# A change to a kernel

A Trainium2 kernel in raw Bass. Each change is traced through the code before it is run; then its result is given, and at the end why.

## The inputs

From the reference program:

~~~python
kernel_name = 'mk_decoder_preln_d2_seqx_r8_af3dd3'
~~~

The reference program's inputs, by name, type and shape:

~~~text
x: float32 [4, 512, 128]
ctx_1024: float32 [4, 77, 128]
fside_BxSxS2_0: float32 [4, 512, 77]
L0_attn_w_in: float32 [384, 128]
L0_attn_b_in: float32 [384]
L0_attn_w_out: float32 [128, 128]
L0_attn_b_out: float32 [128]
L0_xattn_Wq: float32 [128, 128]
L0_xattn_bq: float32 [128]
L0_xattn_Wk: float32 [128, 128]
L0_xattn_bk: float32 [128]
L0_xattn_Wv: float32 [128, 128]
L0_xattn_bv: float32 [128]
L0_xattn_beta_risk: float32 []
L0_xattn_beta_prio: float32 []
L0_xattn_beta_impl: float32 []
L0_ffn_gate_w: float32 [16, 128]
L0_ffn_w_gate: float32 [16, 128, 64]
L0_ffn_w_up: float32 [16, 128, 64]
L0_ffn_w_down: float32 [16, 64, 128]
L0_ffn_ws_gate: float32 [128, 64]
L0_ffn_ws_up: float32 [128, 64]
L0_ffn_ws_down: float32 [64, 128]
L1_attn_q_w: float32 [128, 128]
L1_attn_q_b: float32 [128]
L1_attn_k_w: float32 [128, 128]
L1_attn_k_b: float32 [128]
L1_attn_v_w: float32 [128, 128]
L1_attn_v_b: float32 [128]
L1_attn_conv_w: float32 [128, 1, 3]
L1_attn_conv_b: float32 [128]
L1_attn_out_w: float32 [128, 128]
L1_attn_out_b: float32 [128]
L1_xattn_gamma_media: float32 [128]
L1_xattn_beta_media: float32 [128]
L1_xattn_gamma_lat: float32 [128]
L1_xattn_beta_lat: float32 [128]
L1_xattn_Wq: float32 [128, 1024]
L1_xattn_bq: float32 [1024]
L1_xattn_Wkv: float32 [128, 2048]
L1_xattn_bkv: float32 [2048]
L1_xattn_Wo: float32 [1024, 128]
L1_xattn_bo: float32 [128]
L1_ffn_gate_weight: float32 [32, 128]
L1_ffn_e_score_correction_bias: float32 [32]
L1_ffn_experts_gate_up: float32 [32, 128, 128]
L1_ffn_experts_down: float32 [32, 128, 64]
L1_ffn_shared_gate_w: float32 [128, 128]
L1_ffn_shared_up_w: float32 [128, 128]
L1_ffn_shared_down_w: float32 [128, 128]
~~~

## The kernel

This version passes the check below. Parts that the changes do not touch are left out, as marked.

~~~python
from contextlib import ExitStack
import numpy as np
import concourse.bass as bass
from concourse import mybir
F32 = mybir.dt.float32
F32R = mybir.dt.float32r
BF16 = mybir.dt.bfloat16
ACT = mybir.ActivationFunctionType
ALU = mybir.AluOpType
AX_X = mybir.AxisListType.X
P = 128
B = 4
# ... lines 13 to 24 left out
BF16_ONE = 0x3F80
PARTS = 3
TERMS_Q = [0, 0, 0, 1, 1, 2]
TERMS_K = [0, 1, 2, 0, 1, 0]
KROWS = 96
SLOT_E = 33
ROUTE_ROWS = PARTS * SLOT_E
COLS = {}
_n = 0
for _name, _w in [("a_qkv", 3 * D), ("a_out", D), ("b_q", D), ("b_k", D), ("b_v", D), ("c_gate", 16),
                  ("c_gu", 9 * 2 * D), ("c_down", 9 * D), ("d_q", D), ("d_k", D), ("d_v", D), ("d_out", D),
                  ("e_q", XH * D), ("e_k", XH * D), ("e_vT", XH * D), ("e_o", XH * D), ("f_gate", 32),
                  ("f_gu", 17 * 2 * D), ("f_down", 17 * D)]:
    COLS[_name] = (_n, _n + _w)
    _n += _w
W_COLS = _n
COL = {}
for _name, _w in [("a_bq", 1), ("a_bk", 1), ("a_bv", 1), ("b_bq", 1), ("b_bk", 1), ("d_bq", 1), ("d_bk", 1),
                  ("conv_w", 3), ("conv_b", 1), ("g_lat", 1), ("b_lat", 1), ("g_med", 1), ("b_med", 1),
                  ("e_bo", 1), ("e_bq", XH), ("e_bk", XH), ("e_bv", XH)]:
    COL[_name] = (sum(w for _, w in COL.values()), _w)
N_COL = sum(w for _, w in COL.values())
ROW = {}
for _name, _w in [("a_bo", D), ("b_bv", D), ("d_bv", D), ("d_bo", D), ("g_lat", D), ("b_lat", D),
                  ("g_med", D), ("b_med", D), ("e_score", 32), ("betas", 3)]:
    ROW[_name] = (sum(w for _, w in ROW.values()), _w)
N_ROW = sum(w for _, w in ROW.values())
class Memory:
    def __init__(self, nc, ctx, prefix):
        self.nc, self.ctx, self.prefix = nc, ctx, prefix
    def sb(self, name, shape, dt=F32):
        return self.ctx.enter_context(self.nc.sbuf_tensor(self.prefix + name, shape, dt))
    def sem(self, name):
        return self.ctx.enter_context(self.nc.semaphore(self.prefix + name))
STAGE_SEMS = 55
SEM_SETS = [range(256 - 2 * STAGE_SEMS, 256 - STAGE_SEMS), range(256 - STAGE_SEMS, 256)]
class Stage(Memory):
    def __init__(self, nc, ctx, prefix, k):
        super().__init__(nc, ctx, prefix)
        self.ids = iter(SEM_SETS[k.stage % 2])
        self.last_set = SEM_SETS[(k.stage + 1) % 2] if k.stage else None
        k.stage += 1
    def sem(self, name):
        return self.ctx.enter_context(self.nc.semaphore(self.prefix + name, next(self.ids)))
    def clear_last(self, pool):
        if self.last_set:
            pool.sem_clear(self.last_set)
class Kept:
    pass
def wait_apart(eng, k, sem, value):
    eng.wait_ge(sem, value)
    eng.sem_inc(k.passed, 1)
def col(k, name, i=0, rows=P):
    at = COL[name][0] + i
    return k.cols[0:rows, at:at + 1]
def row(k, name, rows=P):
    at, w = ROW[name]
    return k.rows[0:rows, at:at + w]
def weight(k, name):
    a, b = COLS[name]
    return k.w[:, a:b]
class Norm:
    def __init__(self, m, name, batches=B, tiles=QT, rows=P):
        self.tiles, self.rows = tiles, rows
        n = batches * tiles
        self.stats = m.sb(name + "_stats", [P, n, 6])
        self.mv = m.sb(name + "_mean_var", [P, n, 2])
        self.var_eps = m.sb(name + "_var_eps", [P, n])
        self.rstd = m.sb(name + "_rstd", [P, n])
        self.minus_mean = m.sb(name + "_minus_mean", [P, n])
        self.shift = m.sb(name + "_shift", [P, n])
        self.out = m.sb(name + "_normed", [P, n, D])
        self.stats_done = m.sem(name + "_stats_done")
        self.aggregated = m.sem(name + "_aggregated")
        self.var_ready = m.sem(name + "_var_ready")
        self.rstd_ready = m.sem(name + "_rstd_ready")
        self.shift_ready = m.sem(name + "_shift_ready")
        self.ready = m.sem(name + "_ready")
        self.scalar_ready = m.sem(name + "_scalar_ready")
    def wait_ready(self, eng, b):
# ... lines 105 to 121 stand in the diff
def norm_rstd(pool, k, n, b):
    r, at = n.rows, slice(b * n.tiles, (b + 1) * n.tiles)
    pool.wait_ge(n.var_ready, b + 1)
    pool.tensor_tensor(n.rstd[0:r, at], n.var_eps[0:r, at], k.minus_half[0:r, 0:n.tiles],
                       ALU.pow).then_inc(n.rstd_ready, 1)
    if n.tiles > 1:
        pool.wait_ge(n.rstd_ready, b + 1)
        pool.tensor_tensor(n.shift[0:r, at], n.minus_mean[0:r, at], n.rstd[0:r, at],
                           ALU.mult).then_inc(n.shift_ready, 1)
def scalar_tiles(n):
    return n.tiles - n.tiles // 2
def norm_scalar(act, n, x):
    for b in range(B):
        act.wait_ge(n.shift_ready, b + 1)
        for t in range(b * n.tiles + scalar_tiles(n), (b + 1) * n.tiles):
            last = act.activation(n.out[:, t, :], x[:, t, :], ACT.Identity, bias=n.shift[:, t:t + 1],
                                  scale=n.rstd[:, t:t + 1])
        last.then_inc(n.scalar_ready, 1)
def norm_apply(dve, n, x, b):
    r = n.rows
    dve.wait_ge(n.rstd_ready, b + 1)
    for t in range(b * n.tiles, b * n.tiles + scalar_tiles(n)):
# ... lines 144 to 154 stand in the diff
    for q in range(QT):
        last = pe.transpose(k.ps[:, bank, q * P:(q + 1) * P], src[:, b * QT + q, :], k.ident[:, :])
    return last
RING = 4
PARTS_RING = 6
class Split:
    def __init__(self, m):
        self.full = m.sb("split_full", [P, RING, S])
        self.rest = m.sb("split_rest", [P, RING, S])
        self.parts = m.sb("split_parts", [P, PARTS_RING, PARTS, S], BF16)
        self.full_ready = m.sem("split_full_ready")
        self.high_ready = m.sem("split_high_ready")
        self.rest_ready = m.sem("split_rest_ready")
        self.mid_ready = m.sem("split_mid_ready")
        self.low_ready = m.sem("split_low_ready")
def split_scalar(act, s, widths, stored):
    for i in range(2 * B + 1):
        if i < 2 * B:
            w = widths[i % 2]
            act.wait_ge(s.full_ready, i + 1)
            if i >= PARTS_RING:
                act.wait_ge(stored[(i - PARTS_RING) // 2], 32)
            act.copy(s.parts[:, i % PARTS_RING, 0, 0:w], s.full[:, i % RING, 0:w]).then_inc(s.high_ready, 1)
        if i >= 1:
            j, w = i - 1, widths[(i - 1) % 2]
            act.wait_ge(s.rest_ready, j + 1)
            act.copy(s.parts[:, j % PARTS_RING, 1, 0:w], s.rest[:, j % RING, 0:w]).then_inc(s.mid_ready, 1)
def split_vector(dve, s, widths, make_full):
    for i in range(2 * B + 3):
        if i < 2 * B:
            if i >= RING:
                dve.wait_ge(s.rest_ready, i - RING + 1)
            make_full(i, s.full[:, i % RING, 0:widths[i % 2]]).then_inc(s.full_ready, 1)
        if 1 <= i <= 2 * B:
            j, w = i - 1, widths[(i - 1) % 2]
            dve.wait_ge(s.high_ready, j + 1)
            if j >= RING:
                dve.wait_ge(s.low_ready, j - RING + 1)
            dve.tensor_tensor(s.rest[:, j % RING, 0:w], s.full[:, j % RING, 0:w], s.parts[:, j % PARTS_RING, 0, 0:w],
                              ALU.subtract).then_inc(s.rest_ready, 1)
        if i >= 3:
            j, w = i - 3, widths[(i - 3) % 2]
            dve.wait_ge(s.mid_ready, j + 1)
            dve.tensor_tensor(s.parts[:, j % PARTS_RING, 2, 0:w], s.rest[:, j % RING, 0:w], s.parts[:, j % PARTS_RING, 1, 0:w],
                              ALU.subtract).then_inc(s.low_ready, 1)
def store_parts(sp, k, s, b, widths, stored):
    for i in (0, 1):
        sp.wait_ge(s.low_ready, 2 * b + i + 1)
        w = widths[i]
        sp.dma_start(k.scratch[i, b, :, :, 0:w].rearrange("c p t -> p c t"),
                     s.parts[:, (2 * b + i) % PARTS_RING, :, 0:w]).then_inc(stored[b], 16)
def load_stacks(sp, k, b, widths, stored, signal):
    sp.wait_ge(stored[b], 32)
    for term in range(len(TERMS_Q)):
        at = slice(HD * term, HD * (term + 1))
        for i, (stack, parts) in enumerate(((k.q_stack, TERMS_Q), (k.k_stack, TERMS_K))):
            w = widths[i]
            sp.dma_start(stack[at, b % 2, :, 0:w],
                         k.scratch[i, b, parts[term], :, 0:w].rearrange("(h d) t -> d h t", d=HD)
                         ).then_inc(signal, 16)
STACK_LOADED = 16 * 2 * len(TERMS_Q)
def load_weights(sp, k, name, lo, hi):
    sp.dma_start(k.w[:, lo:hi], k.w_dram[:, lo:hi]).then_inc(k.w_loaded[name], 16)
def attn0_project(nc, k):
    with ExitStack() as ctx:
        m = Stage(nc, ctx, "a_", k)
        n = Norm(m, "norm")
        s = Split(m)
        xT = n.out[:, :, :].rearrange("p (b q) d -> p b (q d)", b=B)
        in_psum, xT_ready = m.sem("x_in_psum"), m.sem("xT_ready")
        q_done, k_done, v_done = m.sem("q_done"), m.sem("k_done"), m.sem("v_done")
        ctx_done, ctx_copied, zeroed = m.sem("ctx_done"), m.sem("ctx_copied"), m.sem("zeroed")
        block = ctx.enter_context(nc.Block())
        scale = float(HD) ** -0.5
        wa = weight(k, "a_qkv")
        @block.sync
        def _(sp):
            x_dram = k.x_dram.rearrange("b (q p) d -> p (b q) d", p=P)
            for b in range(B):
                sp.dma_start(k.x[:, b * QT:(b + 1) * QT, :], x_dram[:, b * QT:(b + 1) * QT, :]
                             ).then_inc(k.x_loaded[b], 16)
            sp.dma_start(k.ident[:, :], k.ident_dram).then_inc(k.small_loaded, 16)
            sp.dma_start(k.cols[:, :], k.cols_dram).then_inc(k.small_loaded, 16)
            sp.dma_start(k.rows[:, :], k.rows_dram.partition_broadcast(P)).then_inc(k.small_loaded, 16)
            sp.dma_start(k.ctxT[:, :], k.ctxT_dram).then_inc(k.small_loaded, 16)
            load_weights(sp, k, "ab", 0, COLS["c_gate"][0])
            for b in range(B):
                store_parts(sp, k, s, b, (S, S), k.a_stored)
                if b == 0:
                    sp.wait_ge(zeroed, 2)
                    load_stacks(sp, k, 0, (S, S), k.a_stored, k.a_loaded[0])
        @block.gpsimd
        def _(pool):
            m.clear_last(pool)
            pool.memset(k.minus_half[:, :], -0.5).then_inc(k.constants_set, 1)
            pool.wait_ge(k.constants_set, 1)
            for b in range(B):
                norm_rstd(pool, k, n, b)
            for b in range(2):
                pool.memset(k.q_stack[0:KROWS, b, :, :].bitcast(F32), 0.0).then_inc(zeroed, 1)
                pool.memset(k.k_stack[0:KROWS, b, :, :].bitcast(F32), 0.0).then_inc(zeroed, 1)
        @block.vector
        def _(dve):
            for i in range(B + 1):
                if i < B:
                    dve.wait_ge(k.x_loaded[i], 16)
                    norm_statistics(dve, n, k.x, i)
                if i >= 1:
                    norm_apply(dve, n, k.x, i - 1)
            dve.wait_ge(ctx_done, 2)
            dve.tensor_tensor(k.ctx_v[0:C, :, :], k.ps[0:C, 7, :].rearrange("c (b d) -> c b d", b=B),
                              row(k, "b_bv", C).unsqueeze(1).broadcast_to([C, B, D]),
                              ALU.add).then_inc(ctx_copied, 1)
            def full(i, out):
                b = i // 2
                if i % 2 == 0:
                    dve.wait_ge(q_done, b + 1)
                    return dve.tensor_scalar(out, k.ps[:, 4 + b, :], col(k, "a_bq"), scale,
                                             ALU.add, ALU.mult)
                dve.wait_ge(k_done, b + 1)
                return dve.tensor_scalar(out, k.ps[:, b, :], col(k, "a_bk"), None, ALU.add)
            split_vector(dve, s, (S, S), full)
        @block.tensor
        def _(pe):
            pe.wait_ge(k.small_loaded, 64)
            pe.wait_ge(k.w_loaded["ab"], 16)
            pe.matmul(k.ps[:, 6, 0:B * C], weight(k, "b_k"), k.ctxT[:, :], start=True,
                      stop=True).then_inc(ctx_done, 1)
            for b in range(B):
                last = pe.matmul(k.ps[0:C, 7, b * D:(b + 1) * D], k.ctxT[:, b * C:(b + 1) * C],
                                 weight(k, "b_v"), start=True, stop=True)
            last.then_inc(ctx_done, 1)
            for i in range(B + 1):
                if i < B:
                    n.wait_ready(pe, i)
                    transpose_batch(pe, k, n.out, i, i).then_inc(in_psum, 1)
                if i == 0:
                    continue
                b = i - 1
                if b == 2:
                    pe.wait_ge(ctx_copied, 2)
                pe.wait_ge(xT_ready, b + 1)
                pe.matmul(k.ps[:, 4 + b, :], wa[:, 0:D], xT[:, b, :], start=True, stop=True).then_inc(q_done, 1)
                pe.matmul(k.ps[:, b, :], wa[:, D:2 * D], xT[:, b, :], start=True, stop=True).then_inc(k_done, 1)
            for b in range(B):
                pe.wait_ge(s.full_ready, 2 * b + 1)
                pe.matmul(k.ps[:, 4 + b, :], wa[:, 2 * D:3 * D], xT[:, b, :], start=True,
                          stop=True).then_inc(v_done, 1)
        @block.scalar
        def _(act):
            norm_scalar(act, n, k.x)
            act.wait_ge(ctx_done, 1)
            act.activation(k.ctx_kT[:, :], k.ps[:, 6, 0:B * C], ACT.Identity,
                           bias=col(k, "b_bk")).then_inc(ctx_copied, 1)
            for b in range(B):
                act.wait_ge(in_psum, b + 1)
                act.copy(xT[:, b, :], k.ps[:, b, :]).then_inc(xT_ready, 1)
            split_scalar(act, s, (S, S), k.a_stored)
            for b in range(B):
                act.wait_ge(v_done, b + 1)
                act.activation(k.vT[:, b, :], k.ps[:, 4 + b, :], ACT.Identity,
                               bias=col(k, "a_bv")).then_inc(k.v_ready, 1)
def attn0_heads(nc, k):
    with ExitStack() as ctx:
        m = Stage(nc, ctx, "ah_", k)
        minus_max = m.sb("minus_max", [P, B * H, QT])
        scored, max_ready, slots_free = m.sem("scored"), m.sem("max_ready"), m.sem("slots_free")
        stack_used = m.sem("stack_used")
        block = ctx.enter_context(nc.Block())
        PAIRS = H // 2
        @block.gpsimd
        def _(pool):
            m.clear_last(pool)
        @block.sync
        def _(sp):
            load_stacks(sp, k, 1, (S, S), k.a_stored, k.a_loaded[1])
            sp.dma_start(k.side[:, :, :], k.side_dram.rearrange("b (q p) c -> p (b q) c", p=P)
                         ).then_inc(k.side_loaded, 16)
            sp.dma_start(k.sel[:, :, :], k.sel_dram).then_inc(k.side_loaded, 16)
            sp.dma_start(k.ident16[:, :], k.ident16_dram).then_inc(k.side_loaded, 16)
            sp.dma_start(k.media[0:C, :, :], k.ctx_dram.rearrange("b c d -> c b d")
                         ).then_inc(k.media_loaded, 16)
            load_weights(sp, k, "cd", COLS["c_gate"][0], COLS["e_q"][0])
            load_weights(sp, k, "e", COLS["e_q"][0], COLS["f_gate"][0])
            load_weights(sp, k, "f", COLS["f_gate"][0], W_COLS)
            for b in range(2, B):
                sp.wait_ge(stack_used, b - 1)
                load_stacks(sp, k, b, (S, S), k.a_stored, k.a_loaded[b])
        @block.tensor
        def _(pe):
            for b in range(B):
                pe.wait_ge(k.a_loaded[b], STACK_LOADED)
# ... lines 347 to 459 left out
        last = pe.matmul(k.ps[:, bank, q * r.experts:(q + 1) * r.experts], xT[:, b, q * P:(q + 1) * P],
                         gate, start=True, stop=True)
# ... lines 462 to 470 left out
        last = pe.transpose(out[0:ROUTE_ROWS, q * P:(q + 1) * P],
                            r.parts[:, b * QT + q, :, :].rearrange("p c e -> p (c e)"), k.ident16[:, :])
    last.then_inc(r.turned, 1)
def attn0_out_xattn0(nc, k):
    with ExitStack() as ctx:
# ... lines 476 to 499 left out
        def _(pool):
            m.clear_last(pool)
            for b in range(B):
                at = slice(b * QT, (b + 1) * QT)
# ... lines 504 to 511 left out
        def _(dve):
            at = ROW["betas"][0]
            dve.tensor_tensor(beta[:, 0:1], k.rows[:, at:at + 1], k.rows[:, at + 1:at + 2],
# ... lines 515 to 517 left out
            dve.tensor_tensor(beta[:, 1:2], beta[:, 0:1], k.rows[:, at + 2:at + 3],
# ... lines 519 to 531 left out
            for b in range(B):
                at = slice(b * QT, (b + 1) * QT)
# ... lines 534 to 538 left out
            norm_all(dve, n, k.x, lambda b: dve.wait_ge(sem["x_ready"], b + 1))
# ... lines 540 to 545 left out
            for b in range(B):
                at = slice(b * QT, (b + 1) * QT)
# ... lines 548 to 554 left out
            for b in range(B):
                at = slice(b * QT, (b + 1) * QT)
# ... lines 557 to 566 left out
            norm_all(dve, n2, k.x, lambda b: dve.wait_ge(sem["x2_ready"], b + 1))
# ... lines 568 to 646 left out
def moe(nc, k, name, gu_name, down_name, units, store):
    with ExitStack() as ctx:
# ... lines 649 to 688 left out
        def _(pe):
# ... lines 690 to 695 left out
            def unit(p, buf, first=False):
                pe.wait_ge(weights_ready, p + 1)
                for b in range(B):
# ... lines 699 to 702 left out
                    for half, (slot, done) in enumerate(((slots[0], gate_done), (slots[1], up_done))):
                        if half == 1 and (not first or b >= 1):
                            pe.wait_ge(silu_done, n)
                        w = slice(half * D, (half + 1) * D)
# ... lines 707 to 756 left out
        def _(dve):
# ... lines 758 to 780 left out
            for b in range(B):
                at = slice(b * QT, (b + 1) * QT)
# ... lines 783 to 786 left out
        def _(sp):
            if store:
                out = k.out_dram.rearrange("b (q p) d -> p (b q) d", p=P)
                for b in range(B):
                    at = slice(b * QT, (b + 1) * QT)
# ... lines 792 to 794 left out
def attn1_project(nc, k):
    with ExitStack() as ctx:
# ... lines 797 to 825 left out
        def _(dve):
            norm_all(dve, n, k.x)
# ... lines 828 to 1041 left out
def attn1_out_latents(nc, k):
    with ExitStack() as ctx:
        m = Stage(nc, ctx, "e0_", k)
        n, n2 = Norm(m, "norm"), Norm(m, "latent")
        nm = Norm(m, "media", tiles=1, rows=C)
# ... lines 1047 to 1057 left out
        def _(pool):
            m.clear_last(pool)
            for b in range(B):
                at = slice(b * QT, (b + 1) * QT)
# ... lines 1062 to 1085 left out
            for b in range(B):
                at = slice(b * QT, (b + 1) * QT)
# ... lines 1088 to 1091 left out
        def _(dve):
# ... lines 1093 to 1101 left out
            norm_all(dve, nm, k.media, lambda b: dve.wait_ge(k.media_loaded, 16))
# ... lines 1103 to 1106 left out
            for b in range(B):
                at = slice(b * QT, (b + 1) * QT)
# ... lines 1109 to 1113 left out
            norm_all(dve, n, k.x, lambda b: dve.wait_ge(sem["x_ready"], b + 1))
            norm_all(dve, n2, n.out, lambda b: n.wait_ready(dve, b))
            for b in range(B):
                at = slice(b * QT, (b + 1) * QT)
# ... lines 1118 to 1121 left out
            for b in range(B):
                at = slice(b * QT, (b + 1) * QT)
# ... lines 1124 to 1127 left out
            for b in range(B):
                at = slice(b * QT, (b + 1) * QT)
# ... lines 1130 to 1142 left out
        def _(pe):
# ... lines 1144 to 1160 left out
            for g in range(2):
                pe.wait_ge(sem["media_low"], g + 1)
                for j in range(4):
                    h = slice((4 * g + j) * D, (4 * g + j + 1) * D)
# ... lines 1165 to 1173 left out
        def _(act):
# ... lines 1175 to 1180 left out
            for b in range(B):
                at = slice(b * QT, (b + 1) * QT)
# ... lines 1183 to 1189 left out
def xattn1_heads(nc, k):
    with ExitStack() as ctx:
# ... lines 1192 to 1262 left out
        def _(pe):
# ... lines 1264 to 1276 left out
            def scores(s, h, b, q):
                v, t = b % 2, slice(q * P, (q + 1) * P)
# ... lines 1279 to 1453 left out
        def _(dve):
# ... lines 1455 to 1471 left out
            def low_turned(u, b, q):
# ... lines 1473 to 1475 left out
                if q < QT:
                    at = slice(q * P, (q + 1) * P)
# ... lines 1478 to 1535 left out
def xattn1_out(nc, k):
    with ExitStack() as ctx:
# ... lines 1538 to 1549 left out
        def _(dve):
            for b in range(B):
                at = slice(b * QT, (b + 1) * QT)
# ... lines 1553 to 1556 left out
            norm_all(dve, n, k.x, lambda b: dve.wait_ge(sem["x_ready"], b + 1))
# ... lines 1558 to 1593 left out
def decoder(nc, x, ctx_token, ctxT, side, w, cols, rows, ident, ident16, sel, out):
# ... lines 1595 to 1597 left out
    k.w_dram, k.cols_dram, k.rows_dram, k.ident_dram = w, cols, rows, ident
    k.ident16_dram, k.sel_dram, k.out_dram = ident16.bitcast(BF16), sel.bitcast(BF16), out
    k.scratch = nc.dram_tensor("split_scratch", [2, B, PARTS, P, S], BF16).ap()
    with ExitStack() as ctx:
# ... lines 1602 to 1606 left out
        k.rows = m.sb("rows", [P, N_ROW])
# ... lines 1608 to 1611 left out
        k.x_loaded = [m.sem(f"x_loaded{b}") for b in range(B)]
# ... lines 1613 to 1673 left out
def pack(i):
# ... lines 1675 to 1730 left out
    return {
# ... lines 1732 to 1735 left out
        "rows": np.concatenate([r[n].reshape(-1) for n in ROW]),
# ... lines 1737 to 1750 left out
~~~

## The check

Each version is built for the chip and then run in the instruction-level simulator with its race detector on. The run must end, and the outputs must be finite and agree with the reference within bounds. A version can fail by a data race, a semaphore race, a deadlock, NaN or inf, wrong values, a read of memory that it has not written, or a refusal by the build. The simulator fills memory that was never written with NaN and refuses most reads of bytes that still belong to an earlier tile. The race detector takes semaphore waits and drains, with what follows from them, as order. Queue order serves between TensorE's matmuls and transposes, except in the row-tile case below; on another engine it does not order a compute instruction's write after an earlier compute instruction's read, whatever the distance. It also counts as data races, when nothing orders them, two engines on one PSUM bank and 32-partition quadrant, reads included; two matmuls from different row tiles of one tiling mode into one bank and quadrant; and two Pool instructions in which different Q7 cores both read or both write the same 16 partitions, the cores being counted from each operand's start partition. A wait on an engine's compute instruction covers its earlier compute instructions. Most reads of SBUF or PSUM bytes last written under another tensor's name are refused, padding included.

## Change 1, to the kernel above

~~~diff
--- before.py
+++ after.py
@@ -105,17 +105,20 @@
         eng.wait_ge(self.ready, b + 1)
         if self.tiles > 1:
             eng.wait_ge(self.scalar_ready, b + 1)
+def norm_tiles(n, b):
+    return range(b * n.tiles, (b + 1) * n.tiles)
 def norm_statistics(dve, n, x, b):
-    r, tiles = n.rows, range(b * n.tiles, (b + 1) * n.tiles)
-    for t in tiles:
-        last = dve.bn_stats(n.stats[0:r, t, :], x[0:r, t, :])
+    for t in norm_tiles(n, b):
+        last = dve.bn_stats(n.stats[0:n.rows, t, :], x[0:n.rows, t, :])
     last.then_inc(n.stats_done, 1)
+def norm_aggregate(dve, n, b):
     dve.wait_ge(n.stats_done, b + 1)
-    for t in tiles:
-        last = dve.bn_aggr(n.mv[0:r, t, :], n.stats[0:r, t, :])
+    for t in norm_tiles(n, b):
+        last = dve.bn_aggr(n.mv[0:n.rows, t, :], n.stats[0:n.rows, t, :])
     last.then_inc(n.aggregated, 1)
+def norm_variance(dve, n, b):
+    r, at = n.rows, slice(b * n.tiles, (b + 1) * n.tiles)
     dve.wait_ge(n.aggregated, b + 1)
-    at = slice(b * n.tiles, (b + 1) * n.tiles)
     if n.tiles > 1:
         dve.tensor_scalar(n.minus_mean[0:r, at], n.mv[0:r, at, 0], -1.0, None, ALU.mult)
     dve.tensor_scalar(n.var_eps[0:r, at], n.mv[0:r, at, 1], EPS, None, ALU.add).then_inc(n.var_ready, 1)
@@ -144,11 +147,17 @@
         last = dve.tensor_scalar(n.out[0:r, t, :], x[0:r, t, :], n.mv[0:r, t, 0:1], n.rstd[0:r, t:t + 1],
                                  ALU.subtract, ALU.mult)
     last.then_inc(n.ready, 1)
-def norm_all(dve, n, x, waits=None):
-    for b in range(B):
-        if waits:
-            waits(b)
-        norm_statistics(dve, n, x, b)
+def norm_all(dve, n, x, prepare=None):
+    for i in range(B + 1):
+        if i < B:
+            if prepare:
+                prepare(i)
+            norm_statistics(dve, n, x, i)
+        if i >= 2:
+            norm_variance(dve, n, i - 2)
+        if i >= 1:
+            norm_aggregate(dve, n, i - 1)
+    norm_variance(dve, n, B - 1)
     for b in range(B):
         norm_apply(dve, n, x, b)
 def transpose_batch(pe, k, src, b, bank):
~~~

### Trace

1. The diff, hunk by hunk.
 - Hunk 1a adds `norm_tiles(n, b)`, a host-side range over `b * n.tiles .. (b + 1) * n.tiles`.
 - Hunk 1b cuts `norm_statistics` down to the `bn_stats` loop. It touches `n.stats`, reads `x` and increments `n.stats_done`.
 - Hunk 1c moves the wait on `n.stats_done` and the `bn_aggr` loop into a new `norm_aggregate`. It touches `n.mv` and increments `n.aggregated`.
 - Hunk 1d moves the wait on `n.aggregated`, the write of `n.minus_mean` and the write of `n.var_eps` into a new `norm_variance`, which increments `n.var_ready`.
 - Hunk 2 rewrites `norm_all` as a loop of B + 1 trips that interleaves statistics, aggregation and variance over batches. The parameter `waits` becomes `prepare`.
 - No buffer, bank, shape or semaphore is added.

2. Hunk 1a. With `n.tiles` = QT, batch b covers tiles b*QT to (b+1)*QT - 1. For `nm` with `tiles=1`, batch b covers tile b alone. The old code built the same ranges, and `n.rows` replaces the local `r`. The slices `n.stats[0:n.rows, t, :]` and `n.mv[0:n.rows, t, :]` are therefore the same operands, on the same engine, with the same legality.

3. Hunk 2, the new `norm_all` by hand with B = 4.
 - i = 0: prepare(0), stats 0.
 - i = 1: prepare(1), stats 1, aggregate 0, which waits `n.stats_done` >= 1.
 - i = 2: prepare(2), stats 2, variance 0 (waits `n.aggregated` >= 1), aggregate 1 (waits `stats_done` >= 2).
 - i = 3: prepare(3), stats 3, variance 1 (`aggregated` >= 2), aggregate 2 (`stats_done` >= 3).
 - i = 4: no stats, variance 2 (`aggregated` >= 3), aggregate 3 (`stats_done` >= 4).
 - After the loop: variance 3 (`aggregated` >= 4), then applies 0 to 3.
 Each batch gets all three parts once, and every wait in those parts names a count that an earlier instruction on the same queue produces.

4. Is the read after write inside `norm_all` still ordered? The Trainium skill's page on VectorE says that the per-op drain does not make a same-engine read of fresh data safe and that a semaphore does. `norm_aggregate` has `dve.wait_ge(n.stats_done, b + 1)`, and the increment sits on the last `bn_stats` of that batch, which covers the earlier ones. `norm_variance` has `dve.wait_ge(n.aggregated, b + 1)` before reading `n.mv`. Both orders survive the move. Different batches use different tile indices, so no two batches share bytes.

5. Does the later `prepare` pattern block itself? For `norm_all(dve, n2, n.out, lambda b: n.wait_ready(dve, b))`, the wait needs `n.ready` and `n.scalar_ready`, and `n.ready` comes from the applies of `n`, issued earlier on the same queue. For `sem["x_ready"]` the producers stand in lines left out. Moving variance 0 behind prepare(1) and prepare(2) could matter only if the producer of x for batch 1 or 2 needs the norm of batch 0. Already in the old `norm_all` all four waits stood ahead of the first `norm_apply`; `var_ready`, `rstd` and `shift` come later than before. Those feed `norm_rstd` on Pool and `norm_scalar` on ScalarE. Whether a producer of x stands behind one of those on its queue lies in left-out lines, so this stays open.

6. Hunk 1b again: `norm_statistics` changed its meaning, so each direct caller has to be looked at. `norm_all` is one. Is there another? In `attn0_project` the vector block reads:
 `for i in range(B + 1):`
 `if i < B: dve.wait_ge(k.x_loaded[i], 16)` and `norm_statistics(dve, n, k.x, i)`
 `if i >= 1: norm_apply(dve, n, k.x, i - 1)`.
 This block does not go through `norm_all`. Neither hunk touches it, and the function is printed whole.

7. That block by hand.
 - i = 0: VectorE waits for `k.x_loaded[0]` = 16, which the sync queue's first DMA supplies, then runs QT `bn_stats`; the last takes `n.stats_done` to 1. The function now returns there.
 - i = 1: VectorE waits for `k.x_loaded[1]`, runs QT `bn_stats`, `stats_done` = 2. Then `norm_apply(dve, n, k.x, 0)` begins with `dve.wait_ge(n.rstd_ready, b + 1)`, that is `rstd_ready` >= 1.

8. Who increments `n.rstd_ready` in this stage? Only `norm_rstd` on Pool: `pool.tensor_tensor(n.rstd[...], ..., ALU.pow).then_inc(n.rstd_ready, 1)`. In front of it stands `pool.wait_ge(n.var_ready, b + 1)`, that is `var_ready` >= 1 for b = 0.

9. Who increments `n.var_ready`? After the change only the last line of `norm_variance`. Its printed callers are the two lines in `norm_all`. The whole body of `attn0_project` holds no call to `norm_variance`, `norm_aggregate` or `norm_all`. Could another stage supply it? `n` is a local `Norm(m, "norm")` of this stage with its own semaphores from `m.sem`, and the VectorE queue cannot go past its wait to a later stage. So `var_ready` stays 0, Pool stays at its wait, `rstd_ready` stays 0, and VectorE stays at `norm_apply`.

10. What else stops with them? `norm_scalar` on ScalarE waits `n.shift_ready` >= 1, which Pool would give after `rstd`. TensorE does its two context products, reaching `ctx_done` = 2, then waits in `n.wait_ready(pe, 0)` on `n.ready`. The sync queue issues its loads, then waits in `store_parts` on `s.low_ready` >= 1, which VectorE's `split_vector` would give. All five queues are stuck on values with no producer in reach.

11. Could another fault be met earlier? Before the stall VectorE writes only `n.stats` for batches 0 and 1 from loaded `k.x`. Pool writes `k.minus_half` and waits on `k.constants_set`. TensorE writes banks 6 and 7 after `small_loaded` = 64 and `w_loaded["ab"]` = 16, and no other engine reads those banks before its own later waits: ScalarE and VectorE are both held ahead of them. `n.mv`, unwritten here, would be read by `norm_apply`, but only behind the `rstd_ready` wait. No new operand is offered to the build, and the names `norm_tiles`, `norm_aggregate`, `norm_variance` are defined at module level before use.

12. Weighing. The reordered `norm_all` is sound in its own waits, apart from the open point of step 5, which belongs to later stages. The direct call in `attn0_project` loses the aggregation and the variance, and the missing `var_ready` increment stops the stage on every schedule, with no race or bad read before it. The forecast is a hang in the first projection stage: VectorE waiting for `rstd_ready`, Pool for `var_ready`.

Verdict before the run: it deadlocks (chance of passing: 2 in 100).

### Result

The version deadlocked.

~~~text
DeadlockException: Deadlock detected!
simulate(): machine quiescent with 41 timeline(s) still parked — deadlock:
  core 0 I-128: parked on SemWait { wait: SyncWait { sync_type: semaphore, id: 149, ant_name: Some("a_norm_rstd_ready"), wait_mode: sem_ge_imm, wait_value: Some(1), wait_reg: None }, receive_overhead_ns: 7 }
[cut]
~~~

## Trying a fix

Steps 6 to 9 found this fault: I-128, parked on `a_norm_rstd_ready` >= 1, is the wait step 7 reached. The list of 41 parked timelines is cut. The direct caller in `attn0_project` needs `norm_aggregate` and `norm_variance`; mending there keeps the split `norm_all` uses.

~~~diff
--- before.py
+++ after.py
@@ -269,4 +269,6 @@
                     dve.wait_ge(k.x_loaded[i], 16)
                     norm_statistics(dve, n, k.x, i)
+                    norm_aggregate(dve, n, i)
+                    norm_variance(dve, n, i)
                 if i >= 1:
                     norm_apply(dve, n, k.x, i - 1)
~~~

The three calls issue the instructions and waits of the old `norm_statistics` in their old order, so `var_ready` again reaches b + 1 and Pool can raise `rstd_ready`. No buffer or semaphore is added. The risk lies in the stages the deadlock hid: `norm_all` now waits for a count after the next batch has raised it, and producers of `x_ready` or direct callers in left-out lines are unseen. The increments of `stats_done` and `aggregated`, all on VectorE's compute instructions, follow one another, so a pass is likely. Chance of passing: 87 in 100.

The patched version passed the check.

The run confirms the missing calls as the fault and finds none behind it in the simulator; the patched version was not run on a chip. It cures the fault: `var_ready` gets its increments in `attn0_project`. It adds no stagger there: aggregation and variance directly follow each batch's statistics, as they did before the change. The stagger in `norm_all` stays. Spreading the calls in that block over trips as `norm_all` does would also need each `norm_apply` moved behind the variance of its batch, or VectorE would again stall at `rstd_ready`. The added calls were not tested alone.

## Why change 1 failed

The rule comes from the code: a wait ends only if the increments it counts are made, on whatever queue, by instructions that can run before that wait has passed. Before the change `norm_statistics` itself ended with the `var_ready` increment, so the direct call was safe without `norm_all`. A chip would hang too: the Trainium skill's page on debugging hangs lists unsatisfiable semaphore waits as a cause. The chip was not run.

The trace in hindsight. Steps 6 to 9 decided it, and they hold.

Step 5 left open whether a producer of x in a later stage waits on the delayed variance, because those lines are left out. The patched version keeps the rewritten `norm_all` unchanged and passes, so the simulator met no such block. The trace named no second fault, and the run showed none.

To carry over. When a helper is split and part of its work moves to new functions, find every direct caller of the old name and check that the moved work is still done for that caller, and that each moved semaphore increment is made at a point that can be reached without first passing a wait that depends on it.
